# A change to a kernel

A Trainium2 kernel in raw Bass. Each change is traced through the code before it is run; then its result is given, and at the end why.

## The inputs

From the reference program:

~~~python
kernel_name = 'mk_lm_tower_d2_tok_ids256_r4_82a087'
~~~

The reference program's inputs, by name, type and shape:

~~~text
x: int32 [16, 128]
L0_tok_W: float32 [50257, 64]
L0_attn_Wq: float32 [64, 64]
L0_attn_Wk: float32 [64, 64]
L0_attn_Wv: float32 [64, 64]
L0_ffn_gamma: float32 [64]
L0_ffn_beta: float32 [64]
L0_ffn_Wr: float32 [64, 8]
L0_ffn_br: float32 [8]
L0_ffn_W1: float32 [8, 64, 128]
L0_ffn_b1: float32 [8, 128]
L0_ffn_W2: float32 [8, 128, 64]
L0_ffn_b2: float32 [8, 64]
L1_attn_Wq: float32 [64, 64]
L1_attn_bq: float32 [64]
L1_attn_Wk: float32 [64, 64]
L1_attn_bk: float32 [64]
L1_attn_Wv: float32 [64, 64]
L1_attn_bv: float32 [64]
L1_attn_Wg: float32 [64, 192]
L1_attn_bg: float32 [192]
L1_attn_input_bias: float32 [64]
L1_attn_norm_scale: float32 [64]
L1_ffn_route_id: int32 [64]
L1_ffn_Wi: float32 [128, 64]
L1_ffn_bi: float32 [128]
L1_ffn_Wr: float32 [2, 16, 128, 128]
L1_ffn_br: float32 [2, 16, 128]
L1_ffn_Ws: float32 [2, 1, 128, 128]
L1_ffn_bs: float32 [2, 1, 128]
L1_ffn_Wo: float32 [64, 128]
L1_ffn_bo: float32 [64]
~~~

## The kernel

This version passes the check below. Parts that the changes do not touch are left out, as marked.

~~~python
from contextlib import ExitStack
import numpy as np
import concourse.bass as bass
from concourse import mybir
P = 128
B = 16
D = 64
HALVES = 2
Q = 4
BQ = B // Q
PQ = BQ // HALVES
C = BQ * D
E = 8
HID = 128
NE1 = 16
L1 = 2
GROUPS = 64
GT = B * P // GROUPS
GQ = GROUPS // Q
PARTS = 3
LEVELS = 7
EPS = 1e-5
SCALE = D ** -0.5
# ... lines 24 to 32 left out
C_SUM = C_CAUSAL + P
# ... lines 34 to 41 left out
(M_V0, M_F, M_I, M_Q, M_K, M_V, M_O) = range(7)
NM = 7
(K_GAMMA, K_BETA, K_BGI, K_IB, K_BGF, K_BQ, K_BK) = range(7)
NK = 7
R_BR = 0
R_NS = R_BR + E
R_BO = R_NS + D
R_BV = R_BO + D
R_BG = R_BV + D
NR = R_BG + D
# ... lines 52 to 54 left out
W_BI = W_B1 + E
NW = W_BI + 1
def shape_constants():
# ... lines 58 to 62 left out
    for n in range(LEVELS):
        half = P >> (n + 1)
        mid = t // (2 * half) * (2 * half) + half
# ... lines 66 to 68 left out
        same = r // (2 * half) == t // (2 * half)
        c[:, C_MASK + n * P:C_MASK + (n + 1) * P] = same & (r % (2 * half) < half) & (t % (2 * half) >= half)
    c[:, C_MASK + LEVELS * P:C_MASK + (LEVELS + 1) * P] = r == t
# ... lines 72 to 75 left out
    freq = np.power(np.float32(10000.0), -((d - d % 2).astype(np.float32) / np.float32(D)))
# ... lines 77 to 91 left out
def tower(nc, table, tokens, route, consts_d, pick_d, wqk_d, diag_d, wr_d, first_d, cols_d, rows_d, hid_d, b2_d,
          routed_d, shared_d, bias_d, shared_bias_d, out):
    with ExitStack() as ctx:
        def sb(name, shape, dt=F32):
            return ctx.enter_context(nc.sbuf_tensor(name, shape, dt))
        def sem(name):
            return ctx.enter_context(nc.semaphore(name))
        psum = ctx.enter_context(nc.psum_tensor("psum", [P, 8, 512], F32))
# ... lines 100 to 102 left out
        diag = sb("diag", [P, NM, P])
        score_w = sb("score_w", [P, P])
        router_w = sb("router_w", [P, HALVES * E])
        first = sb("first", [P, E + 1, HID])
        cols = sb("cols", [P, NK])
        cols2 = sb("cols2", [P, 3])
        rows = sb("rows", [P, NR])
        gate_bias = sb("gate_bias", [P, 2 * HALVES * D])
        hidw = sb("hidw", [P, NW])
        b2 = sb("b2", [P, C])
        pick = sb("pick", [P, E + 1, P], BF16)
# ... lines 114 to 120 stand in the diff
        route_sb = sb("route_sb", [P, GROUPS], I32)
        route_f = sb("route_f", [P, GROUPS])
        one_hot = sb("one_hot", [P, B * P], BF16)
        tok_sb = sb("tok_sb", [P, B], I32)
        ident = consts[:, C_ID:C_ID + P]
        h = sb("h", [P, B * D])
        bn = sb("bn", [P, B, 6])
# ... lines 128 to 134 stand in the diff
        work = sb("work", [P, 5, B * D])
        sc = work[:, 1, :].rearrange("p (a b t) -> p a b t", a=2, b=BQ)
        prob = work[:, 2, :].rearrange("p (a b t) -> p a b t", a=2, b=BQ)
        nmax = sb("nmax", [P, B])
        nbias = sb("nbias", [P, B])
        psums = sb("psums", [P, B])
        rsum = sb("rsum", [P, B])
# ... lines 142 to 156 left out
        kT = work[:, 4, :]
        li = work[:, 2, :]
        sp = work[:, 3, :]
        fs = work[:, 1, :]
        vo = sb("vo", [P, B // 2, 2 * HALVES * D])
        nm = sb("nm", [P, B // 2, P + 1])
        phi = sb("phi", [P, B * D])
        phi_t = sb("phi_t", [P, Q, C])
        iota_t = sb("iota_t", [P, 2, C])
# ... lines 166 to 174 stand in the diff
        feed = G[:, :, :, :].rearrange("p a n c -> p (a n c)").rearrange("p (f c) -> p f c", f=8)
        f0 = feed[:, 0:2, :]
        token = feed[:, 2:4, :]
        f1 = feed[:, 4:6, :]
        f2 = feed[:, 6:8, :]
        outs = kT
# ... lines 181 to 190 left out
        zeroed = sem("zeroed")
# ... lines 192 to 196 left out
        ln_out = sem("ln_out")
# ... lines 198 to 221 left out
        weigh_ok = sem("weigh_ok")
# ... lines 223 to 226 left out
        gates_ps = sem("gates_ps")
        gates_read = sem("gates_read")
# ... lines 229 to 232 left out
        ln_f_ok = sem("ln_f_ok")
# ... lines 234 to 246 left out
        u_ps = sem("u_ps")
        u_read = sem("u_read")
        ms_ok = sem("ms_ok")
        rms_ok = sem("rms_ok")
# ... lines 251 to 253 left out
        layer_ps = [sem(f"layer_ps{n}") for n in range(L1)]
        token_ok = [sem(f"token_ok{n}") for n in range(L1)]
        turned_ps = [sem(f"turned_ps{n}") for n in range(L1)]
        turned_ok = [sem(f"turned_ok{n}") for n in range(L1)]
        fo_ps = sem("fo_ps")
        out_ok = sem("out_ok")
        v_order = sem("v_order")
        g_order = sem("g_order")
        a_order = sem("a_order")
        def qs(q):
            return slice(q * C, (q + 1) * C)
        def per_seq(ap, n=BQ, k=D):
            return ap.unsqueeze(2).to_broadcast([P, n, k])
        def repeated(ap, n, k):
            return ap.unsqueeze(1).to_broadcast([P, n, k])
        block = ctx.enter_context(nc.Block())
        @block.sync
        def _(sp):
            sp.dma_start(tok_sb[:, :], tokens).then_inc(tok_in, 16)
            sp.dma_start(wqk[:, :, :], wqk_d).then_inc(small_in, 16)
            sp.dma_start(consts[:, :], consts_d).then_inc(consts_in, 16)
            sp.dma_start(rows[:, :], rows_d.partition_broadcast(P)).then_inc(small_in, 16)
            sp.wait_ge(zeroed, 4)
            for n in range(HALVES):
                part = slice(n * D, (n + 1) * D)
                sp.dma_start(diag[part, :, part], diag_d).then_inc(diag_in, 16)
                sp.dma_start(router_w[part, n * E:(n + 1) * E], wr_d).then_inc(diag_in, 16)
                sp.dma_start(cols[part, :], cols_d).then_inc(diag_in, 16)
                sp.dma_start(first[part, :, :], first_d).then_inc(first_in, 16)
            sp.dma_start(hidw[:, :], hid_d).then_inc(hid_in, 16)
            sp.dma_start(pick[:, :, :].rearrange("p e m -> p (e m)"), pick_d).then_inc(pick_in, 16)
            for n in range(BQ):
                sp.dma_start(b2[n * E:(n + 1) * E, n * D:(n + 1) * D], b2_d).then_inc(pick_in, 16)
            sp.dma_start(route_sb[:, :], route.partition_broadcast(P)).then_inc(route_in, 16)
            sp.dma_start(shared[:, :], shared_d).then_inc(slots_in, 16)
            sp.dma_start(routed[:, :], routed_d).then_inc(slots_in, 16)
            for n in range(PARTS):
                sp.dma_start(bias_rows[32 * n:32 * n + NE1, :], bias_d).then_inc(bias_in, 16)
            sp.dma_start(bias_sh[:, :], shared_bias_d.partition_broadcast(P)).then_inc(bias_in, 16)
            for q in range(Q):
                sp.wait_ge(out_ok, q + 1)
                sp.dma_start(out[q * BQ:(q + 1) * BQ].rearrange("b t d -> t b d"),
                             outs[:, qs(q)].rearrange("p (b d) -> p b d", b=BQ)).then_inc(out_done, 16)
            sp.wait_ge(out_done, 16 * Q)
        @block.gpsimd
        def _(gp):
            def power(n, q, scale, shift, src, wait, done):
                seqs = slice(q * BQ, (q + 1) * BQ)
                gp.wait_ge(*wait)
                nc.gpsimd.tensor_scalar(var[:, n, seqs], src, scale, shift, ALU.mult, ALU.add).then_inc(g_order, 1)
                count[0] += 1
                gp.wait_ge(g_order, count[0])
                nc.gpsimd.tensor_tensor(rstd[:, n, seqs], var[:, n, seqs], consts[:, C_POW:C_POW + BQ],
                                        ALU.pow).then_inc(done, 1)
            count = [0]
            def norm_power(n, q):
                scale, shift = (1.0 + EPS, EPS * EPS) if n == 1 else (1.0, EPS)
                power(n, q, scale, shift, mv[:, n, q * BQ:(q + 1) * BQ, 1], (ln_stats, n * Q + q + 1), ln_rstd)
            gp.wait_ge(tok_in, 16)
            gp.wait_ge(consts_in, 16)
            for q in range(Q):
# ... lines 315 to 319 left out
                if q >= 1:
                    norm_power(0, q - 1)
            norm_power(0, Q - 1)
            for q in range(Q):
                norm_power(1, q)
            gp.wait_ge(slots_in, 32)
            gp.wait_ge(route_in, 16)
            for n in range(L1):
                nc.gpsimd.tensor_tensor(shared[:, n * HID:(n + 1) * HID], shared[:, n * HID:(n + 1) * HID],
                                        ident, ALU.add).then_inc(g_order, 1)
            count[0] += L1
# ... lines 331 to 338 stand in the diff
                                            routed[:, bass.ds(expert * W, W)], shared[:, :],
                                            ALU.add).then_inc(slot_ok, 1)
            merge(0)
            merge(1)
            for q in range(Q):
                norm_power(2, q)
            def mask_levels(q):
# ... lines 346 to 368 stand in the diff
                act.wait_ge(xT_ps, n * Q + q + 1)
                src = psum[:, q % 2, 0:C]
                if n == 3:
                    copy_apart(src, q, lambda o, i, part: nc.scalar.activation(o, i, ACT.Copy), xT_ok)
                elif n == 1:
                    def affine(o, i, part):
                        return nc.scalar.activation(o, i, ACT.Identity, bias=cols[part, K_BETA:K_BETA + 1],
                                                    scale=cols[part, K_GAMMA:K_GAMMA + 1])
                    affine(xT[:, qs(q)], src, slice(0, P))
                    copy_apart(src, q, affine, xT_ok)
                else:
                    nc.scalar.activation(xT[:, qs(q)], src, ACT.Copy).then_inc(xT_ok, 1)
            def copy_apart(src, q, copy, done):
                for n in range(HALVES):
                    part = slice(n * D, (n + 1) * D)
                    last = copy(apart[part, q, n, :], src[part], part)
                last.then_inc(done, 1)
            def copy_z(q):
                act.wait_ge(z_ps, q + 1)
                copy_apart(psum[:, 2, 0:C], q, lambda o, i, part: nc.scalar.activation(o, i, ACT.Copy), z_ok)
            def softmax_exp(q):
# ... lines 390 to 392 left out
                for j in range(BQ):
                    k = q * BQ + j
                    last = nc.scalar.activation(prob[:, q % 2, j, :], sc[:, q % 2, j, :], ACT.Exp,
                                                bias=nbias[:, k:k + 1], scale=SCALE,
# ... lines 397 to 399 left out
            act.wait_ge(zeroed, 5)
            for i in range(Q + 2):
                if i < Q:
                    copy_xT(0, i)
# ... lines 404 to 407 left out
            copy_xT(1, 0)
            def router_tanh(q):
                act.wait_ge(logit_off, q + 1)
                nc.scalar.activation(off[:, q % 2, :, :], off[:, q % 2, :, :], ACT.Tanh).then_inc(tanh_ok, 1)
            def copy_wT(q):
# ... lines 413 to 416 left out
                nc.scalar.activation(wT_b[0:PARTS * E, q % 2, :], turned_w[0:PARTS * E, 0:512], ACT.Copy)
                nc.scalar.activation(wT_f[0:BQ * E, q % 2, :], psum[0:BQ * E, 1, C:C + P], ACT.Copy).then_inc(wT_ok, 1)
            def gelu(k):
# ... lines 420 to 422 left out
                nc.scalar.activation(hid[:, k % 4, :], psum[:, 3 + k % 2, :], ACT.Gelu,
                                     bias=hidw[:, W_B1 + k % E:W_B1 + k % E + 1]).then_inc(up_ok, 1)
            def copy_yT(q):
# ... lines 426 to 428 left out
                nc.scalar.activation(yT[:, q % 2, :], psum[:, 7, 0:C], ACT.Copy).then_inc(yT_ok, 1)
            act.wait_ge(hid_in, 16)
            act.wait_ge(zeroed, 6)
            router_tanh(0)
            copy_wT(0)
            for k in range(Q * E):
                q, e = k // E, k % E
                gelu(k)
                if e == 0 and q + 1 < Q:
                    copy_xT(1, q + 1)
# ... lines 439 to 442 left out
                if e == 7 and q + 1 < Q:
                    copy_wT(q + 1)
            copy_yT(Q - 1)
# ... lines 446 to 455 stand in the diff
                if q == 0:
                    act.wait_ge(zeroed, 7)
                if q >= 2:
                    act.wait_ge(level_s_ok, q - 1)
# ... lines 460 to 483 stand in the diff
                nc.scalar.activation(li[:, qs(q)], li[:, qs(q)], ACT.Exp).then_inc(decay_ok, 1)
            def copy_decays(q):
                act.wait_ge(decay_ps, q + 1)
                if q >= 2:
# ... lines 488 to 498 stand in the diff
                    copy_score(q)
                for n in range(4):
                    k = 4 * q + n
# ... lines 502 to 504 left out
                    wide = min(2, LEVELS - 2 * n)
                    nc.scalar.activation(G[:, q % 2, 2 * n:2 * n + wide, :].rearrange("p n c -> p (n c)"),
                                         psum[:, k % 2, 0:wide * C], ACT.Exp).then_inc(G_ok, 1)
            def relu_first(q):
                act.wait_ge(f0_ps, q + 1)
                if q == 0:
                    act.wait_ge(u_read, 4 * Q)
                if q >= 2:
                    act.wait_ge(layer_ps[0], q - 1)
                nc.scalar.activation(f0[:, q % 2, :], psum[:, 2, :], ACT.Relu,
                                     bias=hidw[:, W_BI:W_BI + 1]).then_inc(f0_ok, 1)
            def copy_turned(n, q):
                act.wait_ge(turned_ps[n], q + 1)
                if q >= 2 and n == 0:
                    act.wait_ge(layer_ps[1], q - 1)
# ... lines 520 to 533 stand in the diff
                k = n * Q + q
                pe.wait_ge(ln_out, k + 1)
                if k >= 2:
                    pe.wait_ge(xT_ok, k - 1)
                for b in range(PQ):
                    last = nc.tensor.transpose(psum[:, q % 2, b * P:(b + 1) * P],
                                               xn[:, q * C + b * P:q * C + (b + 1) * P], ident)
                last.then_inc(xT_ps, 1)
# ... lines 542 to 547 left out
            def project(q):
# ... lines 549 to 551 left out
                nc.tensor.matmul(psum[:, 2, 0:C], score_w[:, :], xT[:, qs(q)], start=True, stop=True).then_inc(z_ps, 1)
            def scores(q):
# ... lines 554 to 556 left out
                for b in range(PQ):
                    last = nc.tensor.matmul(psum[:, 5 + q % 2, b * 2 * P:(b + 1) * 2 * P],
                                            xT[:, q * C + b * P:q * C + (b + 1) * P],
# ... lines 560 to 563 left out
                for b in range(PQ):
                    last = nc.tensor.matmul(psum[:, 3 + q % 2, b * P:(b + 1) * P],
                                            xT[:, q * C + b * P:q * C + (b + 1) * P], diag[:, M_V0, :],
                                            start=True, stop=True)
                last.then_inc(v_ps, 1)
            def attend(q):
# ... lines 570 to 573 left out
                for b in range(PQ):
                    for n in range(HALVES):
                        at = slice(b * P + n * D, b * P + (n + 1) * D)
                        last = nc.tensor.matmul(psum[:, 7, at], prob[:, q % 2, b * HALVES + n, :],
                                                vs[:, q % 2, at], start=True, stop=True)
# ... lines 579 to 590 left out
            def router(q):
# ... lines 592 to 596 left out
                for b in range(PQ):
                    last = nc.tensor.matmul(psum[:, 1, b * HALVES * E:(b + 1) * HALVES * E],
                                            xT[:, q * C + b * P:q * C + (b + 1) * P], router_w[:, :],
                                            start=True, stop=True)
                last.then_inc(logit_ps, 1)
            def turn_weights(q):
                pe.wait_ge(weights_ok, q + 1)
                for b in range(PQ):
                    for n in range(HALVES):
                        at = (n * PQ + b) * P
# ... lines 607 to 620 left out
            def spread(k):
# ... lines 622 to 625 left out
                if k >= 2:
                    pe.wait_ge(weigh_ok, k - 1)
                nc.tensor.matmul(psum[:, 5 + k % 2, :], pick[:, k % E, :], wT_b[:, k // E % 2, :],
                                 start=True, stop=True).then_inc(spread_ps, 1)
            def down(k):
                pe.wait_ge(weigh_ok, k + 1)
# ... lines 632 to 672 left out
            experts_out(Q - 1)
            def gates(q):
                pe.wait_ge(xT_ok, 2 * Q + q + 1)
# ... lines 676 to 690 stand in the diff
                                            diag[:, M_V:M_O + 1, :].rearrange("p m c -> p (m c)"),
                                            start=True, stop=True)
                last.then_inc(vo_ps, 1)
# ... lines 694 to 702 stand in the diff
                                            kT[:, q * C + b * P:q * C + (b + 1) * P],
                                            apart[:, q, :, b * P:(b + 1) * P], start=True, stop=True)
                last.then_inc(score_ps, 1)
            def decays(q):
# ... lines 707 to 711 left out
                for k, src in enumerate((phi, li)):
                    for b in range(PQ):
                        last = nc.tensor.transpose(psum[:, 4, k * C + b * P:k * C + (b + 1) * P],
                                                   src[:, q * C + b * P:q * C + (b + 1) * P], ident)
                last.then_inc(decay_ps, 1)
            def normaliser(q):
# ... lines 718 to 720 left out
                for b in range(PQ):
                    k = q * BQ + b * HALVES
                    last = nc.tensor.matmul(psum[:, 7, k:k + HALVES],
# ... lines 724 to 736 stand in the diff
                normaliser(q)
            def arguments(q, n):
                k = 4 * q + n
# ... lines 740 to 744 left out
                for j in range(min(2, LEVELS - 2 * n)):
                    at = C_SUM + (2 * n + j) * P
                    last = nc.tensor.matmul(psum[:, k % 2, j * C:(j + 1) * C], consts[:, at:at + P],
                                            phi_t[:, q, :], start=True, stop=True)
                last.then_inc(arg_ps, 1)
            def recall(q, n):
# ... lines 751 to 756 left out
                for j in range(2):
                    lv = 2 * n + j
                    for b in range(PQ):
                        for s in range(HALVES):
                            at = slice(b * P + s * D, b * P + (s + 1) * D)
                            rhs = (vg[:, k % 4, j, at] if lv < LEVELS else
                                   vo[:, q * PQ + b, s * D:(s + 1) * D])
                            w = (b * HALVES + s) * P
                            last = nc.tensor.matmul(psum[:, 2 + k % 2, j * C + b * P + s * D:
                                                         j * C + b * P + (s + 1) * D],
                                                    level_s[:, q % 2, lv, w:w + P], rhs, start=True, stop=True)
                last.then_inc(u_ps, 1)
            for i in range(Q + 1):
# ... lines 770 to 774 left out
                if i < 2:
                    score(i + 2)
            def feed_first(q):
                pe.wait_ge(xT_ok, 3 * Q + q + 1)
                if q == 0:
                    pe.wait_ge(u_read, 4 * Q)
                else:
                    pe.wait_ge(f0_ok, q)
                nc.tensor.matmul(psum[:, 2, :], first[:, E, :], apart[:, q, :, :].rearrange("p h c -> p (h c)"),
                                 start=True, stop=True).then_inc(f0_ps, 1)
            def feed_layer(n, q):
# ... lines 786 to 790 left out
                for t in range(BQ):
                    nc.tensor.matmul(psum[:, 3 + n, t * P:(t + 1) * P],
                                     one_hot[:, (q * BQ + t) * P:(q * BQ + t + 1) * P],
# ... lines 794 to 799 stand in the diff
                    pe.wait_ge(turned_ok[0], q + 1)
                for g in range(GQ):
                    t, r = g // (P // GT), g % (P // GT) * GT
                    w = ((q % 2 * GQ + g) * L1 + n) * HID
                    last = nc.tensor.matmul(psum[r:r + GT, 3 + n, t * P:(t + 1) * P],
                                            (f0, f1)[n][:, q % 2, g * GT:(g + 1) * GT], slots[:, w:w + HID],
                                            start=False, stop=g == GQ - 1, skip_group_check=True)
                last.then_inc(layer_ps[n], 1)
# ... lines 808 to 817 left out
            def feed_last(q):
# ... lines 819 to 821 left out
                for b in range(PQ):
                    for n in range(HALVES):
                        at = b * P + n * D
                        last = nc.tensor.matmul(psum[:, 7, at:at + D],
# ... lines 826 to 837 stand in the diff
                    turn(0, i)
                if 0 <= i - 1 < Q:
                    turn(1, i - 1)
# ... lines 841 to 843 left out
        def _(dve):
            count = [0]
            def link(ins):
                count[0] += 1
                ins.then_inc(v_order, 1)
                dve.wait_ge(v_order, count[0])
            nc.vector.memset(diag[:, :, :], 0.0).then_inc(zeroed, 1)
            nc.vector.memset(router_w[:, :], 0.0).then_inc(zeroed, 1)
            nc.vector.memset(b2[:, :], 0.0).then_inc(zeroed, 1)
            nc.vector.memset(bias_rows[:, :], 0.0).then_inc(zeroed, 1)
            nc.vector.memset(score_w[:, :], 0.0).then_inc(score_w_ok, 1)
# ... lines 855 to 861 stand in the diff
            nc.vector.tensor_copy(score_w[0:D, 0:D], psum[0:D, 7, 0:D])
            nc.vector.tensor_copy(score_w[D:P, D:P], psum[D:P, 7, 0:D]).then_inc(score_w_ok, 1)
            dve.wait_ge(small_in, 32)
            dve.wait_ge(diag_in, 16 * 6)
            for n in range(2):
                for s in range(HALVES):
                    nc.vector.tensor_copy(gate_bias[:, (n * HALVES + s) * D:(n * HALVES + s + 1) * D],
                                          rows[:, R_BV + n * D:R_BV + (n + 1) * D])
            link(nc.vector.tensor_tensor(cols2[:, 0:1], cols[:, K_BGI:K_BGI + 1], cols[:, K_IB:K_IB + 1], ALU.add))
            link(nc.vector.tensor_scalar(cols2[:, 0:1], cols2[:, 0:1], 0.1, None, ALU.mult))
            nc.vector.tensor_scalar(cols2[:, 2:3], cols[:, K_BK:K_BK + 1], SCALE, None, ALU.mult).then_inc(setup_ok, 1)
            def feed_biases():
# ... lines 874 to 879 left out
                link(nc.vector.tensor_tensor(bias_rows[:, :], bias_rows[:, :], bias_sh[:, :], ALU.add))
                for n, spans in enumerate((((0, P),), ((32, 64), (64, P)), ((64, P),))):
                    for lo, hi in spans:
                        if n > 0:
                            link(nc.vector.tensor_tensor(bias_rows[lo:hi, :], bias_rows[lo:hi, :],
                                                         bias_b[lo:hi, :], ALU.subtract))
# ... lines 886 to 894 left out
            def normalise(n, q):
                dve.wait_ge(ln_rstd, n * Q + q + 1)
                for b in range(q * BQ, (q + 1) * BQ):
                    last = nc.vector.tensor_scalar(xn[:, b * D:(b + 1) * D], h[:, b * D:(b + 1) * D],
                                                   mv[:, n, b, 0:1], rstd[:, n, b:b + 1], ALU.subtract, ALU.mult)
                last.then_inc(ln_out, 1)
            def embed(q):
                dve.wait_ge(embed_in[q], 16 * BQ)
                link(nc.vector.tensor_tensor(h[:, qs(q)].rearrange("p (b d) -> p b d", b=BQ),
                                             h[:, qs(q)].rearrange("p (b d) -> p b d", b=BQ),
                                             repeated(consts[:, C_POS:C_POS + D], BQ, D), ALU.add))
                stats(0, q)
            def softmax_bias(q):
# ... lines 908 to 910 left out
                nc.vector.tensor_tensor(sc[:, q % 2, :, :],
                                        psum[:, 5 + q % 2, :].rearrange("p (b t) -> p b t", b=BQ),
                                        repeated(consts[:, C_CAUSAL:C_CAUSAL + P], BQ, P),
                                        ALU.subtract).then_inc(s_masked, 1)
                dve.wait_ge(s_masked, q + 1)
                seqs = slice(q * BQ, (q + 1) * BQ)
                link(nc.vector.tensor_reduce(nmax[:, seqs], sc[:, q % 2, :, :], AX.X, ALU.max, negate=True))
                nc.vector.tensor_scalar(nbias[:, seqs], nmax[:, seqs], SCALE, None, ALU.mult).then_inc(s_bias, 1)
            def scale_v(q):
                seqs = slice(q * BQ, (q + 1) * BQ)
# ... lines 921 to 928 left out
            def add_attention(q):
                dve.wait_ge(av_ps, q + 1)
                nc.vector.tensor_tensor(h[:, qs(q)], psum[:, 7, 0:C], h[:, qs(q)], ALU.add).then_inc(av_added, 1)
# ... lines 932 to 934 left out
            for i in range(Q + 4):
# ... lines 936 to 944 left out
                if 0 <= i - 5 < Q:
                    normalise(1, i - 5)
            normalise(1, Q - 1)
            def choose(q):
# ... lines 949 to 951 left out
                link(nc.vector.tensor_tensor(lg, psum[:, 1, 0:BQ * E].rearrange("p (b e) -> p b e", b=BQ),
                                             repeated(rows[:, R_BR:R_BR + E], BQ, E), ALU.add))
# ... lines 954 to 956 left out
                link(nc.vector.tensor_tensor(flat, flat, repeated(consts[:, C_TIE:C_TIE + E * E], BQ, E * E),
                                             ALU.mult))
                nc.vector.tensor_reduce(se, cmp, AX.X, ALU.add)
                link(nc.vector.tensor_reduce(bk, cmp.rearrange("p b e j -> p b j e"), AX.X, ALU.add))
                link(nc.vector.tensor_tensor(se, se, bk, ALU.subtract))
                link(nc.vector.tensor_tensor(se, se, repeated(consts[:, C_RANK:C_RANK + E], BQ, E), ALU.is_lt))
                link(nc.vector.tensor_tensor(bk, se, lg, ALU.mult))
                link(nc.vector.tensor_reduce(lsum[:, a, :], bk, AX.X, ALU.add))
                link(nc.vector.tensor_scalar(lsum[:, a, :], lsum[:, a, :], 0.5, None, ALU.mult))
                nc.vector.tensor_tensor(off[:, a], lg, per_seq(lsum[:, a, :], BQ, E), ALU.subtract).then_inc(logit_off, 1)
            def weights(q):
# ... lines 968 to 971 left out
                link(nc.vector.tensor_scalar(off[:, a], off[:, a], 0.5, 0.5, ALU.mult, ALU.add))
                link(nc.vector.tensor_tensor(wfull[:, a], off[:, a], sel[:, a], ALU.mult))
                link(nc.vector.tensor_copy(wsplit[:, a, :, 0, :], wfull[:, a]))
                link(nc.vector.tensor_tensor(wrest[:, a], wfull[:, a], wsplit[:, a, :, 0, :], ALU.subtract))
                link(nc.vector.tensor_copy(wsplit[:, a, :, 1, :], wrest[:, a]))
                link(nc.vector.tensor_tensor(wrest[:, a], wrest[:, a], wsplit[:, a, :, 1, :], ALU.subtract))
                nc.vector.tensor_copy(wsplit[:, a, :, 2, :], wrest[:, a]).then_inc(weights_ok, 1)
            def weigh(k):
                dve.wait_ge(up_ok, k + 1)
                dve.wait_ge(spread_ps, k + 1)
                nc.vector.tensor_tensor(hid[:, k % 4, :], psum[:, 5 + k % 2, :], hid[:, k % 4, :],
                                        ALU.mult).then_inc(weigh_ok, 1)
            def add_experts(q):
                dve.wait_ge(y_ps, q + 1)
                nc.vector.tensor_tensor(h[:, qs(q)], psum[:, 2, 0:C], h[:, qs(q)], ALU.add).then_inc(y_added, 1)
# ... lines 987 to 990 left out
            for k in range(Q * E):
# ... lines 992 to 999 left out
                if e == 5 and q >= 1:
                    normalise(2, q - 1)
            feed_biases()
            add_experts(Q - 1)
            normalise(2, Q - 1)
            def add_vo_bias(q):
                dve.wait_ge(vo_ps, q + 1)
                nc.vector.tensor_tensor(vo[:, q * PQ:(q + 1) * PQ, :],
                                        psum[:, 7, :].rearrange("p (b c) -> p b c", b=PQ),
# ... lines 1009 to 1015 stand in the diff
                    last = nc.vector.tensor_tensor_scan(nm[:, b, 1:P + 1], sp[:, at], li[:, at], 0.0, ALU.add, ALU.min)
                link(last)
                pairs = slice(q * PQ, (q + 1) * PQ)
                def two(tile):
                    return tile[:, qs(q)].rearrange("p (b t) -> p b t", b=PQ)
                link(nc.vector.tensor_tensor(two(phi), nm[:, pairs, 1:P + 1], nm[:, pairs, 0:P], ALU.subtract))
                nc.vector.tensor_tensor(two(phi), two(phi), two(sp), ALU.subtract)
                nc.vector.tensor_tensor(two(li), nm[:, pairs, 1:P + 1], two(li), ALU.subtract).then_inc(expo_ok, 1)
            def normaliser(q):
                dve.wait_ge(decay_ok, q + 1)
                link(nc.vector.tensor_tensor(sp[:, qs(q)], li[:, qs(q)], kT[:, qs(q)], ALU.mult))
                for b in range(q * PQ, (q + 1) * PQ):
                    at = slice(b * P, (b + 1) * P)
                    last = nc.vector.tensor_tensor_scan(sp[:, at], fs[:, at], sp[:, at], 0.0, ALU.mult, ALU.add)
                link(last)
                nc.vector.tensor_tensor(sp[:, qs(q)], sp[:, qs(q)], qT[:, qs(q)], ALU.mult).then_inc(nq_ok, 1)
# ... lines 1032 to 1037 left out
            def add_q_bias(q):
                dve.wait_ge(gates_ps, q + 1)
                bias = cols[:, K_BQ:K_BQ + 1]
                nc.vector.tensor_scalar(qT[:, qs(q)], psum[:, 4, 0:C], bias, None, ALU.add)
                for n in range(HALVES):
                    part = slice(n * D, (n + 1) * D)
                    last = nc.vector.tensor_scalar(apart[part, q, n, :], psum[part, 4, 0:C], bias[part], None,
                                                   ALU.add)
# ... lines 1046 to 1058 left out
            link(nc.vector.tensor_copy(rden[:, :], psum[:, 7, 0:B]))
# ... lines 1060 to 1063 left out
            link(nc.vector.memset(G[:, :, LEVELS:LEVELS + 1, :], 1.0))
            dve.wait_ge(sig_ok, 1)
            def level_v(q, n):
                k = 4 * q + n
                dve.wait_ge(G_ok, k + 1)
                if k >= 4:
                    dve.wait_ge(u_ps, k - 3)
                wide = min(2, LEVELS - 2 * n)
# ... lines 1072 to 1076 left out
            def level_u(q, n):
                k = 4 * q + n
                dve.wait_ge(u_ps, k + 1)
                nc.vector.tensor_tensor(ug[:, 2 * n:2 * n + 2, :].rearrange("p n c -> p (n c)"),
# ... lines 1081 to 1083 left out
            def gate_out(q):
                seqs = slice(q * BQ, (q + 1) * BQ)
                dve.wait_ge(u_read, 4 * q + 4)
                link(nc.vector.tensor_reduce(acc[:, :], ug[:, :, :].rearrange("p n c -> p c n"), AX.X, ALU.add))
# ... lines 1088 to 1093 left out
                nc.vector.tensor_reduce(var[:, 3, seqs], sq[:, :].rearrange("p (b d) -> p b d", b=BQ), AX.X,
                                        ALU.add).then_inc(ms_ok, 1)
            def add_recurrence(q):
                seqs = slice(q * BQ, (q + 1) * BQ)
                g3 = gated[:, q % 2, :].rearrange("p (b d) -> p b d", b=BQ)
                dve.wait_ge(rms_ok, q + 1)
                link(nc.vector.tensor_tensor(g3, g3, per_seq(rstd[:, 4, seqs]), ALU.mult))
# ... lines 1101 to 1124 stand in the diff
                    dve.wait_ge(turned_ps[n], q)
                nc.vector.tensor_scalar(token[:, n, :], psum[:, 3 + n, :], 0.0, None, ALU.max).then_inc(token_ok[n], 1)
            for i in range(Q + 2):
                if i < Q:
# ... lines 1129 to 1131 left out
                if 0 <= i - 2 < Q:
                    q = i - 2
                    dve.wait_ge(fo_ps, q + 1)
                    nc.vector.tensor_tensor(outs[:, qs(q)], psum[:, 7, 0:C], h[:, qs(q)], ALU.add).then_inc(out_ok, 1)
def kernel(**inputs):
# ... lines 1137 to 1140 left out
    arrays = {
# ... lines 1142 to 1147 left out
        "diag": np.stack([a["L0_attn_Wv"].T, wg[:, D:2 * D], wg[:, 0:D], a["L1_attn_Wq"], a["L1_attn_Wk"],
# ... lines 1149 to 1151 left out
        "cols": np.stack([a["L0_ffn_gamma"], a["L0_ffn_beta"], bg[0:D], a["L1_attn_input_bias"], bg[D:2 * D],
                          a["L1_attn_bq"], a["L1_attn_bk"]], 1),
        "rows": np.concatenate([a["L0_ffn_br"], a["L1_attn_norm_scale"], a["L1_ffn_bo"], a["L1_attn_bv"],
                                bg[2 * D:]]),
        "hid": np.concatenate([a["L0_ffn_W2"].transpose(1, 0, 2).reshape(HID, E * D), a["L1_ffn_Wo"].T,
                               a["L0_ffn_b1"].T, a["L1_ffn_bi"][:, None]], 1),
        "b2": a["L0_ffn_b2"],
        "routed": a["L1_ffn_Wr"].transpose(3, 1, 0, 2).reshape(HID, NE1 * L1 * HID),
        "shared": a["L1_ffn_Ws"][:, 0].transpose(2, 0, 1).reshape(HID, L1 * HID),
        "bias": a["L1_ffn_br"].transpose(1, 0, 2).reshape(NE1, L1 * HID),
        "shared_bias": a["L1_ffn_bs"].reshape(L1 * HID),
# ... lines 1163 to 1169 left out
    out = nc.dram_tensor("out_0", (B, P, D), F32, kind="ExternalOutput").ap()
# ... lines 1171 to 1173 left out
~~~

## The check

Each version is built for the chip and then run in the instruction-level simulator with its race detector on. The run must end, and the outputs must be finite and agree with the reference within bounds. A version can fail by a data race, a semaphore race, a deadlock, NaN or inf, wrong values, a read of memory that it has not written, or a refusal by the build. The simulator fills memory that was never written with NaN and refuses most reads of bytes that still belong to an earlier tile.

## Change 1, to the kernel above

~~~diff
--- before.py
+++ after.py
@@ -114,7 +114,7 @@
         ident_b = pick[:, E, :]
         routed = sb("routed", [P, NE1 * L1 * HID])
         shared = sb("shared", [P, L1 * HID])
-        slots = sb("slots", [P, 2 * GQ * L1 * HID])
+        slots_a = sb("slots_a", [P, 2 * GQ * L1 * HID])
         bias_rows = sb("bias_rows", [P, L1 * HID])
         bias_sh = sb("bias_sh", [P, L1 * HID])
         bias_b = sb("bias_b", [P, L1 * HID], BF16)
@@ -128,7 +128,7 @@
         mv = sb("mv", [P, 4, B, 2])
         var = sb("var", [P, 5, B])
         rstd = sb("rstd", [P, 5, B])
-        norm = sb("norm", [P, 2, B * D])
+        norm = sb("norm", [P, 3, B * D])
         xn = norm[:, 0, :]
         xT = norm[:, 1, :]
         apart = sb("apart", [P, Q, HALVES, C])
@@ -166,9 +166,10 @@
         rden = sb("rden", [P, B])
         score = sb("score", [P, 2, BQ * P])
         level_s = sb("level_s", [P, 2, LEVELS + 1, BQ * P])
+        slots_b = level_s[:, :, :, :].rearrange("p a n t -> p (a n t)")
         G = work[:, 0:4, :].rearrange("p (a n) (m c) -> p a (n m) c", a=2, c=C)
         vg = hid[:, :, :].rearrange("p k (m c) -> p k m c", m=2)
-        ug = norm[:, :, :].rearrange("p n (m c) -> p (n m) c", c=C)
+        ug = norm[:, 1:3, :].rearrange("p n (m c) -> p (n m) c", c=C)
         acc = sb("acc", [P, C])
         gated = sb("gated", [P, 2, C])
         sq = sb("sq", [P, C])
@@ -331,8 +332,9 @@
             gp.wait_ge(g_order, count[0])
             W = L1 * HID
             def merge(q):
-                if q >= 2:
-                    gp.wait_ge(layer_ps[1], q - 1)
+                slots = (slots_a, slots_b)[q // 2]
+                if q >= 2:
+                    gp.wait_ge(u_ps, 4 * (q + 1))
                 with gp.Fori(0, GQ) as g:
                     expert = gp.value_load(route_sb[0:1, bass.ds(g + q * GQ, 1)], min_val=0, max_val=NE1 - 1)
                     nc.gpsimd.tensor_tensor(slots[:, bass.ds(g * W + q % 2 * GQ * W, W)],
@@ -346,23 +348,28 @@
                 gp.wait_ge(score_ok, q + 1)
                 if q >= 2:
                     gp.wait_ge(u_ps, 4 * (q - 1))
-                for n in range(2, LEVELS + 1):
+                for n in range(3, LEVELS + 1):
                     mask = consts[:, C_MASK + n * P:C_MASK + (n + 1) * P]
                     last = nc.gpsimd.tensor_tensor(
                         level_s[:, q % 2, n, :].rearrange("p (b t) -> p b t", b=BQ),
                         score[:, q % 2, :].rearrange("p (b t) -> p b t", b=BQ),
                         repeated(mask, BQ, P), ALU.mult)
                 last.then_inc(level_s_ok, 1)
-            for i in range(Q + 1):
-                if i < Q:
-                    mask_levels(i)
+            def rms_power(q):
+                power(4, q, 1.0 / D, 1e-8, var[:, 3, q * BQ:(q + 1) * BQ], (ms_ok, q + 1), rms_ok)
+            mask_levels(0)
+            for i in range(Q):
+                if i + 1 < Q:
+                    mask_levels(i + 1)
                 if i >= 1:
-                    q = i - 1
-                    power(4, q, 1.0 / D, 1e-8, var[:, 3, q * BQ:(q + 1) * BQ], (ms_ok, q + 1), rms_ok)
-            for q in range(Q):
-                norm_power(3, q)
-            for q in range(2, Q):
-                merge(q)
+                    rms_power(i - 1)
+                if i >= 2:
+                    norm_power(3, i - 2)
+            merge(2)
+            rms_power(Q - 1)
+            norm_power(3, Q - 2)
+            norm_power(3, Q - 1)
+            merge(3)
         @block.scalar
         def _(act):
             def copy_xT(n, q):
@@ -446,10 +453,13 @@
             act.wait_ge(setup_ok, 1)
             def gates(q):
                 act.wait_ge(gates_ps, q + 1)
-                nc.scalar.activation(li[:, qs(q)], psum[:, 2, 0:C], ACT.Tanh, bias=cols2[:, 0:1], scale=0.1)
-                nc.scalar.activation(sp[:, qs(q)], psum[:, 2, C:2 * C], ACT.Relu, bias=cols[:, K_BGF:K_BGF + 1])
-                nc.scalar.activation(fs[:, qs(q)], psum[:, 2, C:2 * C], ACT.Abs, bias=cols[:, K_BGF:K_BGF + 1])
-                nc.scalar.activation(kT[:, qs(q)], psum[:, 3, 0:C], ACT.Identity, bias=cols2[:, 2:3],
+                nc.scalar.activation(li[:, qs(q)], psum[:, 2 + q % 2 * 3, 0:C], ACT.Tanh, bias=cols2[:, 0:1],
+                                     scale=0.1)
+                nc.scalar.activation(sp[:, qs(q)], psum[:, 2 + q % 2 * 3, C:2 * C], ACT.Relu,
+                                     bias=cols[:, K_BGF:K_BGF + 1])
+                nc.scalar.activation(fs[:, qs(q)], psum[:, 2 + q % 2 * 3, C:2 * C], ACT.Abs,
+                                     bias=cols[:, K_BGF:K_BGF + 1])
+                nc.scalar.activation(kT[:, qs(q)], psum[:, 3 + q % 2 * 3, 0:C], ACT.Identity, bias=cols2[:, 2:3],
                                      scale=SCALE).then_inc(gates_read, 1)
             def copy_score(q):
                 act.wait_ge(score_ps, q + 1)
@@ -460,24 +470,23 @@
                     act.wait_ge(u_ps, 4 * (q - 1))
                 src = psum[:, 5 + q % 2, :].rearrange("p (b t) -> p b t", b=BQ)
                 dst = level_s[:, q % 2, :, :].rearrange("p n (b t) -> p n b t", b=BQ)
-                nc.scalar.activation(dst[0:64, 0, :, 64:128], src[0:64, :, 64:128], ACT.Copy)
-                for s in (0, 64):
-                    nc.scalar.activation(dst[s:s + 32, 1, :, s + 32:s + 64], src[s:s + 32, :, s + 32:s + 64],
-                                         ACT.Copy)
+                for n in range(3):
+                    half = P >> (n + 1)
+                    for s in range(0, P, 2 * half):
+                        at = slice(s + half, s + 2 * half)
+                        nc.scalar.activation(dst[s:s + half, n, :, at], src[s:s + half, :, at], ACT.Copy)
                 nc.scalar.activation(score[:, q % 2, :], psum[:, 5 + q % 2, :], ACT.Copy).then_inc(score_ok, 1)
-            for i in range(Q + 2):
+            for i in range(Q + 1):
                 if i < Q:
                     copy_xT(2, i)
                 if 0 <= i - 1 < Q:
                     gates(i - 1)
-                if 0 <= i - 2 < 2:
-                    copy_score(i - 2)
+            nc.scalar.activation(fs[:, :], fs[:, :], ACT.Sigmoid).then_inc(a_order, 1)
             act.wait_ge(vo_ok, Q)
             nc.scalar.activation(vo[:, :, P:2 * P], vo[:, :, P:2 * P], ACT.Sigmoid).then_inc(sig_ok, 1)
+            act.wait_ge(a_order, 1)
             for q in range(Q):
-                nc.scalar.activation(fs[:, qs(q)], fs[:, qs(q)], ACT.Exp, scale=-1.0).then_inc(a_order, 1)
-                act.wait_ge(a_order, q + 1)
-                nc.scalar.activation(fs[:, qs(q)], fs[:, qs(q)], ACT.Ln, bias=1.0).then_inc(ln_f_ok, 1)
+                nc.scalar.activation(fs[:, qs(q)], fs[:, qs(q)], ACT.Ln).then_inc(ln_f_ok, 1)
             def decays(q):
                 act.wait_ge(expo_ok, q + 1)
                 nc.scalar.activation(fs[:, qs(q)], phi[:, qs(q)], ACT.Exp)
@@ -488,11 +497,14 @@
                     act.wait_ge(vi_ok, q - 1)
                 nc.scalar.activation(phi_t[:, q, :], psum[:, 4, 0:C], ACT.Copy)
                 nc.scalar.activation(iota_t[:, q % 2, :], psum[:, 4, C:2 * C], ACT.Copy).then_inc(decay_t, 1)
+            copy_score(0)
             for i in range(Q + 1):
                 if i < Q:
                     decays(i)
                 if i >= 1:
                     copy_decays(i - 1)
+                if i == 2:
+                    copy_score(1)
             act.wait_ge(den_ps, Q)
             for q in range(Q):
                 if q >= 2:
@@ -520,14 +532,16 @@
                 if q >= 2 and n == 1:
                     act.wait_ge(fo_ps, q - 1)
                 nc.scalar.activation((f1, f2)[n][:, q % 2, :], psum[:, 5 + n, :], ACT.Copy).then_inc(turned_ok[n], 1)
-            for i in range(Q + 2):
+            copy_xT(3, 0)
+            relu_first(0)
+            for i in range(Q + 1):
+                if i + 1 < Q:
+                    copy_xT(3, i + 1)
+                    relu_first(i + 1)
                 if i < Q:
-                    copy_xT(3, i)
-                    relu_first(i)
+                    copy_turned(0, i)
                 if 0 <= i - 1 < Q:
-                    copy_turned(0, i - 1)
-                if 0 <= i - 2 < Q:
-                    copy_turned(1, i - 2)
+                    copy_turned(1, i - 1)
         @block.tensor
         def _(pe):
             def transpose_x(n, q):
@@ -676,15 +690,19 @@
                 if q == 0:
                     pe.wait_ge(y_added, Q)
                     pe.wait_ge(up_ok, Q * E)
+                    pe.wait_ge(weigh_ok, Q * E)
                     pe.wait_ge(yT_ok, Q)
-                else:
-                    pe.wait_ge(gates_read, q)
+                if q >= 2:
+                    pe.wait_ge(gates_read, q - 1)
+                for k, (bank, at) in zip((M_I, M_F, M_K), ((2, 0), (2, C), (3, 0))):
+                    nc.tensor.matmul(psum[:, bank + q % 2 * 3, at:at + C], diag[:, k, :], xT[:, qs(q)],
+                                     start=True, stop=True)
+                if q >= 1:
                     pe.wait_ge(q_ok, q)
+                last = nc.tensor.matmul(psum[:, 4, 0:C], diag[:, M_Q, :], xT[:, qs(q)], start=True, stop=True)
+                last.then_inc(gates_ps, 1)
+                if q >= 1:
                     pe.wait_ge(vo_ok, q)
-                for k, (bank, at) in zip((M_I, M_F, M_Q, M_K), ((2, 0), (2, C), (4, 0), (3, 0))):
-                    last = nc.tensor.matmul(psum[:, bank, at:at + C], diag[:, k, :], xT[:, qs(q)],
-                                            start=True, stop=True)
-                last.then_inc(gates_ps, 1)
                 for b in range(PQ):
                     last = nc.tensor.matmul(psum[:, 7, b * 2 * P:(b + 1) * 2 * P],
                                             xT[:, q * C + b * P:q * C + (b + 1) * P],
@@ -694,9 +712,9 @@
             def score(q):
                 pe.wait_ge(gates_read, q + 1)
                 pe.wait_ge(q_ok, q + 1)
-                if q == 0:
-                    pe.wait_ge(weigh_ok, Q * E)
-                if q >= 2:
+                if q < 2:
+                    pe.wait_ge(gates_read, Q)
+                else:
                     pe.wait_ge(score_ok, q - 1)
                 for b in range(PQ):
                     last = nc.tensor.matmul(psum[:, 5 + q % 2, b * 2 * P:(b + 1) * 2 * P],
@@ -724,13 +742,13 @@
                                             sp[:, q * C + b * P:q * C + (b + 1) * P],
                                             consts[:, C_HALF:C_HALF + HALVES], start=True, stop=True)
                 last.then_inc(den_ps, 1)
-            for i in range(Q + 2):
+            for i in range(Q + 1):
                 if i < Q:
                     transpose_x(2, i)
                 if 0 <= i - 1 < Q:
                     gates(i - 1)
-                if 0 <= i - 2 < 2:
-                    score(i - 2)
+            score(0)
+            score(1)
             for q in range(Q):
                 decays(q)
             for q in range(Q):
@@ -794,6 +812,7 @@
                                      bias_b[:, n * HID:(n + 1) * HID], start=t == 0, stop=False,
                                      skip_group_check=True)
                 pe.wait_ge(slot_ok, GQ * (q + 1))
+                slots = (slots_a, slots_b)[q // 2]
                 if n == 0:
                     pe.wait_ge(f0_ok, q + 1)
                 else:
@@ -826,12 +845,15 @@
                                                 f2[:, q % 2, n * C + b * P:n * C + (b + 1) * P],
                                                 hidw[:, W_WO:W_WO + D], start=True, stop=True)
                 last.then_inc(fo_ps, 1)
+            transpose_x(3, 0)
+            feed_first(0)
             for i in range(Q + 2):
-                if i < Q:
-                    transpose_x(3, i)
-                    feed_first(i)
+                if i + 1 < Q:
+                    transpose_x(3, i + 1)
                 if i < Q:
                     feed_layer(0, i)
+                if i + 1 < Q:
+                    feed_first(i + 1)
                 if 0 <= i - 1 < Q:
                     feed_layer(1, i - 1)
                 if i < Q:
@@ -855,7 +877,7 @@
             nc.vector.memset(apart[:, :, :, :], 0.0).then_inc(zeroed, 1)
             nc.vector.memset(wT_b[:, :, :], 0.0)
             nc.vector.memset(wT_f[:, :, :], 0.0).then_inc(zeroed, 1)
-            nc.vector.memset(level_s[:, :, 0:2, :], 0.0).then_inc(zeroed, 1)
+            nc.vector.memset(level_s[:, :, 0:3, :], 0.0).then_inc(zeroed, 1)
             link(nc.vector.memset(nm[:, :, 0:1], 0.0))
             dve.wait_ge(score_w_ps, 1)
             dve.wait_ge(score_w_ok, 1)
@@ -1009,7 +1031,7 @@
                                         repeated(gate_bias[:, :], PQ, 2 * HALVES * D), ALU.add).then_inc(vo_ok, 1)
             def stabiliser(q):
                 dve.wait_ge(ln_f_ok, q + 1)
-                nc.vector.tensor_tensor(sp[:, qs(q)], sp[:, qs(q)], fs[:, qs(q)], ALU.add)
+                nc.vector.tensor_tensor(sp[:, qs(q)], sp[:, qs(q)], fs[:, qs(q)], ALU.subtract)
                 link(nc.vector.tensor_scalar(li[:, qs(q)], li[:, qs(q)], -10.0, None, ALU.mult))
                 for b in range(q * PQ, (q + 1) * PQ):
                     at = slice(b * P, (b + 1) * P)
@@ -1101,24 +1123,27 @@
                 link(nc.vector.tensor_tensor(g3, g3, repeated(rows[:, R_NS:R_NS + D], BQ, D), ALU.mult))
                 link(nc.vector.tensor_tensor(h[:, qs(q)], h[:, qs(q)], gated[:, q % 2, :], ALU.add))
                 stats(3, q)
-            for i in range(Q + 2):
+            for i in range(Q + 1):
                 for n in range(4):
                     if i < Q:
                         level_v(i, n)
                     if 1 <= i <= Q:
                         level_u(i - 1, n)
+                if 3 <= i:
+                    normalise(3, i - 3)
                 if 1 <= i <= Q:
                     gate_out(i - 1)
                 if 2 <= i:
                     add_recurrence(i - 2)
+            add_recurrence(Q - 1)
+            normalise(3, Q - 2)
+            normalise(3, Q - 1)
+            dve.wait_ge(ln_out, 4 * Q)
             for q in range(Q):
-                normalise(3, q)
-                dve.wait_ge(ln_out, 3 * Q + q + 1)
-                nc.vector.tensor_tensor(h[:, qs(q)].rearrange("p (b d) -> p b d", b=BQ),
-                                        h[:, qs(q)].rearrange("p (b d) -> p b d", b=BQ),
-                                        repeated(rows[:, R_BO:R_BO + D], BQ, D), ALU.add).then_inc(v_order, 1)
-            count[0] += Q
-            dve.wait_ge(v_order, count[0])
+                last = nc.vector.tensor_tensor(h[:, qs(q)].rearrange("p (b d) -> p b d", b=BQ),
+                                               h[:, qs(q)].rearrange("p (b d) -> p b d", b=BQ),
+                                               repeated(rows[:, R_BO:R_BO + D], BQ, D), ALU.add)
+            link(last)
             def relu_tokens(n, q):
                 dve.wait_ge(layer_ps[n], q + 1)
                 if q >= 1:
~~~

### Trace

1. The diff, in order.
   - `slots` becomes `slots_a`, same size.
   - `norm` grows from 2 to 3 planes of B*D.
   - `slots_b` is a flat view of `level_s`; `ug` moves to planes 1:3 of `norm`.
   - `merge(q)` picks `slots_a`/`slots_b` by `q // 2` and waits `u_ps` for q >= 2.
   - `mask_levels` starts at level 3; the GpSimd tail is reordered (`rms_power`, `norm_power(3, .)`, `merge`).
   - ACT `gates` alternates PSUM banks 2/3 and 5/6.
   - `copy_score` writes three levels; its first two calls move later; softplus is rebuilt as Sigmoid then Ln on `fs`.
   - The ACT feed loop runs one step ahead.
   - PE `gates`, `score`, their loop, the feed loop and the `slots` choice change.
   - DVE: the memset covers levels 0:3; `stabiliser` subtracts; `normalise(3, .)` joins the recurrence loop; the R_BO add gets a trailing `link`.

2. Slots. `level_s` holds 2 * 8 * 512 = 8192 fp32; `slots_a` holds 2 * 16 * 2 * 128 = 8192. Does merge(2) overwrite live scores? Its half is 0, elements 0 to 4095, which is `level_s[:, 0]`, used by q = 0 and 2. It waits `u_ps` >= 12, so recall(2, 0..3) is done. merge(3) takes half 1 and waits 16. The PE reads `slots_b` for q = 2 and 3 with `w` from `q % 2`, after `slot_ok` >= 48 and 64. Closed.

3. `norm`. xn is plane 0, xT plane 1, `ug` planes 1 and 2. normalise(3, 0) now writes xn while `ug` is live; the planes are disjoint. Plane 2 is written by `level_u` before `gate_out` reads it. For n == 3, `copy_xT` writes only `apart`, so xT is not written under `ug`. Growth is 4 KiB per partition and the total cannot be formed from the printed allocations.

4. GpSimd and DVE waits in the recurrence. At GpSimd i = 1, mask_levels(2) and rms_power(0) run; at i = 2, mask_levels(3), rms_power(1), norm_power(3, 0). DVE at i = 2 runs gate_out(1), giving `ms_ok` 2, then add_recurrence(0), giving the statistics for norm_power(3, 0). DVE at i = 3 then waits in normalise(3, 0) for exactly that power. At i = 4, normalise(3, 1) needs norm_power(3, 1), issued at GpSimd i = 3 after rms_power(2), fed by gate_out(2) at DVE i = 3. At the end add_recurrence(3) needs `rms_ok` 4, behind merge(2), which needs only `u_ps` 12. No cycle is seen. `dve.wait_ge(ln_out, 4 * Q)` separates the reads of h from the R_BO additions, and `link(last)` orders the latter.

5. PE `gates`. gates(0) uses banks 2, 3; gates(1) uses 5, 6; gates(2) returns to 2, 3 after `gates_read` >= 1; gates(3) to 5, 6 after >= 2. Banks 5 and 6 last held `spread` output, read by `weigh`; the new `weigh_ok` wait covers that. Bank 4 is rewritten after `q_ok` >= q, bank 7 after `vo_ok` >= q. `gates_ps` sits on the last of the four matmuls, and the Trainium skill, on the TensorE page, states that matmuls complete in program order. score(0) and score(1) wait `gates_read` >= 4 before overwriting banks 5 and 6. Closed.

6. ACT softplus. The lines at the join are, inside `gates(3)` at i = 4:
   `nc.scalar.activation(fs[:, qs(q)], ... ACT.Abs, ...)`, then `nc.scalar.activation(kT[:, qs(q)], ... ).then_inc(gates_read, 1)`, and right after the loop
   `nc.scalar.activation(fs[:, :], fs[:, :], ACT.Sigmoid).then_inc(a_order, 1)`.
   The algebra is right: ln(sigmoid(|f|)) = -ln(1 + exp(-|f|)), and the DVE now subtracts. What orders the read of `fs[:, 768:1024]`, that is `qs(3)`, after its write? The last ACT wait before it is `gates_ps` >= 4, which precedes the Abs. No ACT wait on `gates_read` lies between. The removed `copy_score` calls could not have served at i = 4 either.

7. Did an earlier wait do this work in the old code? There, `act.wait_ge(vo_ok, Q)` stood before the Exp. The PE's gates(3) had waited `gates_read` >= 3, so quarters 0 to 2 were covered through `vo_ok`. Quarter 3 was read only after `act.wait_ge(a_order, 3)`, whose increment came from Exp(2), issued behind gates(3). Now one instruction reads all four quarters, ahead of the `vo_ok` wait. The `a_order` wait comes after the Sigmoid and protects only Ln.

8. Does the queue order close it? ScalarE is a strict FIFO by the PSUM page, but the VectorE page of the Trainium skill says that the drain between operations does not make a same-engine read-after-write safe, and records a stale ScalarE accumulator output used as the next operation's operand. The kernel itself treats the matter so: `Exp` to `Ln` was split by `a_order`, and every dependent DVE pair goes through `link`. One intervening ACT instruction (kT) stands between the Abs and the Sigmoid; that page does record one intervening DVE operation removing staleness in its measurement, but this is no semaphore order, and a race detector has nothing to pair. The suspicion stands: an unordered write and read of `fs` in quarter 3, and the in-place write is unordered with the Abs write too.

9. Quarters 0 to 2 of the same read: copy_xT(2, 3) is the last copy before gates(2) and gates(3), and PE gates(3) waited `gates_read` >= 2, so `gates_ps` 4 covers gates(0) and gates(1) only. Quarter 2 is therefore unordered as well.

10. `copy_score`. Levels 0 to 2 with half 64, 32, 16 write rows s..s+half and columns s+half..s+2*half, matching the mask; the memset now zeroes those three levels, and `zeroed` 7 is waited. score(2) waits `score_ok` >= 1, from copy_score(0) ahead of the decays. Closed.

11. Feed. PE: transpose(3, 0), first(0), then transpose(3, 1), layer(0, 0), first(1). ACT: copy, relu 0, copy, relu 1, turned(0, 0). relu_first(2) waits `layer_ps[0]` >= 1, already issued at PE i = 0; copy_turned(0, 2) waits `layer_ps[1]` >= 1, from PE i = 1. No cycle is seen; the PE lines between are partly left out.

12. Weighing. The slot alias, bank alternation and reordered recurrence close. What remains is the Sigmoid over `fs[:, :]`, issued with no wait after the Abs writes of gates(2) and gates(3). It is present on every schedule, as the ACT stream is fixed. The values may even come out right, but the detector is on. The forecast is a data race on `fs`.

Verdict before the run: it fails with a data race (chance of passing: 8 in 100).

### Result

The version failed with a data race.

~~~text
RaceCondition: Single-core race (core 0)
READ(work) without proper synchronization with prior op WRITE(work) which is Activation instruction #103, but this READ is only synchronized with Activation instructions through #100.
Prior Instruction I-606 : ACT Activation out=[dt.float32@work_set+1536:[[5120, 128], [1, 256]]] in=[dt.float32@psum_set+1280:[[4096, 128], [1, 256]], dt.float32@cols_set+4:[[7, 128], [1, 1]], 1, 0] func=ActivationFunctionType.Abs 
Current Instruction I-613 : ACT Activation out=[dt.float32@work_set+1024:[[5120, 128], [1, 1024]]] in=[dt.float32@work_set+1024:[[5120, 128], [1, 1024]], 0, 1, 0] func=ActivationFunctionType.Sigmoid  update:S[a_order]++1
~~~

## Trying a fix

Steps 9 and 12 found it: I-606 writes work_set+1536 from psum_set+1280, so #103 is the `Abs` of gates(2). I-613, the Sigmoid, reads all of `fs` but is synchronised only through #100. A wait for `gates_read` at Q covers both late quarters.

~~~diff
--- before.py
+++ after.py
@@ -482,4 +482,5 @@
                 if 0 <= i - 1 < Q:
                     gates(i - 1)
+            act.wait_ge(gates_read, Q)
             nc.scalar.activation(fs[:, :], fs[:, :], ACT.Sigmoid).then_inc(a_order, 1)
             act.wait_ge(vo_ok, Q)
~~~

The fourth `gates_read` increment comes from the kT activation of gates(3), after every `Abs`, so the Sigmoid's read and in-place write are both ordered. All four increments are issued ahead of the wait on the same engine, so no cycle arises, and no space is added. The risk is a second fault hidden behind this one, in the aliased slots, the moved `ug` or the reordered recurrence; the printed waits appear to close them. Chance of passing: 80 in 100.

The patched version passed the check.

The pass confirms that, in the simulator, the wait orders every `Abs` write before the Sigmoid's read and write, and that no second fault was hidden; the patched version was not run on a chip. The patch cures the fault and leaves the change whole.

## Why change 1 failed

The rule comes from the message: an ACT read needs synchronisation with an earlier ACT write, although both stand in one instruction stream.

Before the change, `act.wait_ge(vo_ok, Q)` covered quarters 0 to 2 and `act.wait_ge(a_order, q + 1)` at q = 2 covered quarter 3, as step 7 traces.

On a chip it is unclear. The Trainium skill's VectorE page denies that the drain orders same-engine reads, but measured one intervening DVE operation as enough; here one ACT instruction (quarter 3) or five (quarter 2) stand between, and the page's measurement is not of this ScalarE case.

The trace in hindsight. The forecast was right. Steps 6, 7 and 9 decided it, and they hold; step 9 reached quarter 2, the one the message names. Step 12 is false in "issued with no wait after the Abs writes of gates(2) and gates(3)": the `gates_ps` >= 4 wait stands after the Abs of gates(2), but reaches only #100. The result settles step 8's doubt whether queue order satisfies the detector: it does not. Step 8 is false in "every dependent DVE pair goes through `link`": in `softmax_bias` the write of `sc` and its `tensor_reduce` are ordered by `dve.wait_ge(s_masked, q + 1)`; that pair still goes through a semaphore, so the argument holds. Step 3 leaves the space total open; the build of the patched version settles it. Step 11 rests partly on left-out PE lines; the pass of the patched version settles that no deadlock arises there in the simulator.

To carry over. When an instruction is widened to touch more of a buffer, or is moved ahead of a wait, check that some wait or explicit drain before it covers the last write to every part that it reads or writes, and the earlier reads of every part that it writes, also, off TensorE (whose matmuls complete in program order, though different row tiles that write one PSUM bank and quadrant can still need such a wait or drain), where the writer or reader stands earlier on the same engine.
